# A change to a kernel

A Trainium2 kernel in Tile for eight cores. Each change is traced through the code before it is run; then its result is given, and at the end why.

## The inputs

From the reference program:

~~~python
kernel_name = 'mk_adaln_d1_jaxref_r4_faec64'
~~~

The reference program's inputs, by name, type and shape, before any split over the cores:

~~~text
L0_attn_x: bfloat16 [4, 1024, 1024]
L0_attn_wq_w: bfloat16 [1024, 1024]
L0_attn_wq_b: bfloat16 [1024]
L0_attn_wk_w: bfloat16 [1024, 256]
L0_attn_wk_b: bfloat16 [256]
L0_attn_wv_w: bfloat16 [1024, 256]
L0_attn_wv_b: bfloat16 [256]
L0_attn_wo_w: bfloat16 [1024, 1024]
L0_attn_wo_b: bfloat16 [1024]
L0_ffn_router_w: bfloat16 [4, 1024]
L0_ffn_A: bfloat16 [4, 16, 1024]
L0_ffn_B: bfloat16 [4, 1024, 16]
L0_c: bfloat16 [4, 1024]
L0_wmod: bfloat16 [1024, 6144]
~~~

## The kernel

This version passes the check below. Parts that the changes do not touch are left out, as marked.

~~~python
import contextlib
import math
import numpy as np
import concourse.bass as bass
import concourse.tile as tile
from concourse import mybir
from concourse.libnrt import PhysicalAddress, get_dma_mask_from_physical, logical_to_physical_core_id
F32 = mybir.dt.float32
F16 = mybir.dt.float16
BF16 = mybir.dt.bfloat16
ALU = mybir.AluOpType
AF = mybir.ActivationFunctionType
AX = mybir.AxisListType
PSUM = bass.MemoryType.PSUM
# ... lines 15 to 17 left out
UNITS = 4
# ... lines 19 to 30 left out
LIGHT = 0.5
LARGE, SMALL, NONE = range(3)
class Jobs:
    def __init__(self):
        self.queue, self.now, self.held, self.closed = [], 0, None, False
    def add(self, name, gen, *behind, kind=LARGE):
        self.queue.append([name, gen, 0, kind, behind])
# ... lines 38 to 74 left out
    def finish(self, name):
        while any(j[0] == name for j in self.queue):
            self.advance(self.held or next(j for j in self.queue if j[0] == name))
    def drain(self):
        while self.queue:
            self.now += 1
            for job in list(self.queue):
                if job in self.queue and self.may_run(job):
                    self.advance(job)
                    while self.held:
                        self.advance(job)
def kernel(tc, ins, outs):
# ... lines 87 to 89 left out
    bq, bk, bv, bo = (ins["L0_attn_w%s_b" % k] for k in "qkvo")
    router, A, B = ins["L0_ffn_router_w"], ins["L0_ffn_A"], ins["L0_ffn_B"]
    out = outs[0][:, :, :].rearrange("b s d -> (b s) d")
    groups = [list(range(8))]
    pool_only = [mybir.EngineType.Pool]
    pid = nc.partition_id()
    batch = pid // 2
    def after(inst, *earlier):
        for e in earlier:
            tc.add_manual_dep(inst.ins, e.ins.name, SYNC_DEP, reason="keeps the DMA queues free for the exchange")
    with (
        tc.sbuf_pool(name="cst", bufs=1) as cst,
        tc.sbuf_pool(name="wrk", bufs=3) as wrk,
        tc.sbuf_pool(name="ppool", bufs=12) as ppool,
        tc.tile_pool(name="psO", bufs=1, space=PSUM) as psO,
        tc.tile_pool(name="psM", bufs=1, space=PSUM) as psM,
        tc.tile_pool(name="dram", bufs=1, space=bass.MemoryType.DRAM) as dram,
        contextlib.ExitStack() as stack,
    ):
        early_cm = tc.tile_pool(name="psE", bufs=6, space=PSUM)
        psE = early_cm.__enter__()
        nc.scalar.preload_act_table_set("natural_log_exp_and_others")
        csb = cst.tile([32, 128], BF16, name="csb")
        nc.sync.dma_start(csb[:], cin[:, :].rearrange("b (c p) -> (b c) p", p=128))
        ident_d = nc.inline_tensor(np.eye(128, dtype=np.float32))
        identf = cst.tile([128, 128], F32, name="identf")
# ... lines 116 to 138 stand in the diff
        mallB = cst.tile([128, 8, 16], F32, name="mallB")
        KT = [cst.tile([128, 2, 512], F16, name="KT%d" % k) for k in range(2)]
        V = [[cst.tile([128, 4, 4, 33], F16, name="V%d%d" % (k, i)) for i in range(2)] for k in range(2)]
        land = dram.tile([3, 8, 128, 1024], BF16, name="land")
# ... lines 143 to 154 stand in the diff
        sil = cst.tile([32, 128], F32, name="sil")
        nc.vector.tensor_scalar(sil[:], csb[:], -80.0, -1.0, ALU.max, ALU.mult)
        nc.scalar.activation(sil[:], sil[:], AF.Exp)
        nc.scalar.activation(sil[:], sil[:], AF.Ln, bias=1.0)
        nc.scalar.activation(sil[:], sil[:], AF.Exp, scale=-1.0)
        ident = cst.tile([128, 128], F16, name="ident")
        nc.vector.tensor_copy(ident[:], identf[:])
        identb = cst.tile([128, 128], BF16, name="identb")
        nc.vector.tensor_copy(identb[:], identf[:])
        silh = cst.tile([32, 128], F16, name="silh")
        nc.vector.tensor_mul(silh[:], sil[:], csb[:])
        tp = psM.tile([128, 32], F16, tag="m", name="tp")
        nc.tensor.transpose(tp[:], silh[:], ident[0:32, 0:32])
        silT = cst.tile([128, 4, 8], F16, name="silT")
        modA = cst.tile([128, 16], F32, name="modA")
        modB = cst.tile([128, 32], F32, name="modB")
        def modulation(wm, nb, mall, sem, mod):
            mps = psM.tile([128, nb, 4], F32, tag="m", name="mps")
# ... lines 173 to 178 left out
            yield
            mloc = cst.tile([128, nb * 4], F32, name="mloc%d" % nb)
            evacs["mod%d" % nb] = nc.vector.tensor_copy(mloc[:], mps[:].rearrange("p j b -> p (j b)"))
            inc = cc.remote_dma_broadcast_einops(mall[:], mloc[:], remote_sem=sem, repeat="R p f -> S p R f")
            cc.wait_inc(sem, inc, acquire=[mall[:]])
            yield
            nc.vector.tensor_copy(
                mod[:], mall[:].rearrange("p r (j b) -> p (r j) b", b=4)[:, :, bass.ds(batch, 1)].rearrange("p n b -> p (n b)")
            )
            yield
        evacs = {}
        sa, ca = modA[:, 0:8], modA[:, 8:16]
        ga, sb, cb, gb = (modB[:, 8 * v : 8 * v + 8] for v in range(4))
        first_mod = modulation(wmA, 2, mallA, s_mod[0], modA)
        hT = [cst.tile([128, 512], F16, name="hT%d" % c) for c in range(8)]
        xh = cst.tile([128, 4, 1024], F16, name="xh", tag="xh_osb")
        tps = [psE.tile([128, 2, 512], F16, tag="e", name="tps%d" % k) for k in range(4)]
        warm = psO.tile([128, 512], F32, tag="o", name="warm")
        stats = [cst.tile([128, 12], F32, name="st%d" % t) for t in range(4)]
        mvs = [cst.tile([128, 4], F32, name="mv%d" % t) for t in range(4)]
        def ln_stats(t):
            nc.vector.bn_stats(stats[t][:, 0:6], xs[:, t, 0:512])
            nc.vector.bn_stats(stats[t][:, 6:12], xs[:, t, 512:1024])
            nc.vector.bn_aggr(mvs[t][:, 0:2], stats[t][:])
            nc.scalar.activation(mvs[t][:, 2:3], mvs[t][:, 1:2], AF.Ln, bias=epsv[:])
            nc.scalar.activation(mvs[t][:, 2:3], mvs[t][:, 2:3], AF.Exp, scale=-0.5)
        def ln_apply(t, on_act):
            mean, rstd, nmr = mvs[t][:, 0:1], mvs[t][:, 2:3], mvs[t][:, 3:4]
            if on_act:
                nc.vector.scalar_tensor_tensor(nmr, mean, -1.0, rstd, ALU.mult, ALU.mult)
                nc.scalar.activation(xh[:, t], xs[:, t], AF.Identity, bias=nmr, scale=rstd)
            else:
                nc.vector.tensor_scalar(xh[:, t], xs[:, t], mean, rstd, ALU.subtract, ALU.mult)
        def turn(t):
            for c in range(8):
                nc.tensor.transpose(tps[c // 2][:, c % 2, t * 128 : (t + 1) * 128], xh[:, t, c * 128 : (c + 1) * 128], ident[:])
# ... lines 215 to 222 stand in the diff
        ln_stats(1)
        ln_apply(0, True)
        next(first_mod)
        next(first_mod)
        ln_apply(1, True)
        turn(0)
        ln_stats(2)
        turn(1)
# ... lines 231 to 237 stand in the diff
        nc.vector.tensor_scalar_add(ca, ca, 1.0)
        ln_apply(3, False)
        turn(3)
        for c in (0, 2, 1, 3, 4, 6, 5, 7):
            src = tps[c // 2][:, c % 2]
            if c // 2 % 2 == 0:
                nc.vector.tensor_scalar(hT[c][:], src, ca[:, c : c + 1], sa[:, c : c + 1], ALU.mult, ALU.add)
            else:
# ... lines 246 to 252 stand in the diff
            nc.gpsimd.memset(V[0][i][:, :, :, 32:33], 1.0)
        QT = cst.tile([128, 8, 512], F16, name="QT")
        wqg = wqs[:].rearrange("p c (i j f d) -> p c i f j d", i=2, j=4, f=4)
        def send_pair(dst, src, sem):
            for arm in tc.SwitchCoreId(pool_only):
                to, n = _peer(arm, (arm.logical % 8) ^ 1)
                assert n == ENGINES_SAME
                cc.remote_dma(dst, src, remote_sem=sem, **to)
            cc.wait_inc(sem, ENGINES_SAME, acquire=[dst])
        def k_proj(i, pool, tag, split=(2, 5)):
            ps = pool.tile([128, 512], F32, tag=tag, name="kps")
            for n, c in enumerate((0, 2, 1, 3, 4, 6, 5, 7)):
                nc.tensor.matmul(ps[:], wks[:, c, i * 128 : (i + 1) * 128], hT[c][:], start=(n == 0), stop=(n == 7))
                if n in split:
                    yield 3.0, 0, True, LARGE
            if i == 0:
                for h in range(2):
                    nc.scalar.activation(KT[0][:, 0, 256 * h : 256 * h + 256], ps[:, 256 * h : 256 * h + 256], AF.Identity, bias=bcol[:, 8:9])
            else:
                nc.vector.tensor_scalar_add(KT[0][:, 1], ps[:], bcol[:, 9:10])
            send_pair(KT[1][:, i], KT[0][:, i], s_k[i])
            yield 2.0, 0, False, NONE
        ordered = {}
        def q_order(g):
            wqp = wrk.tile([128, 8, 128], BF16, name="wqp", tag="wqp", bufs=2)
            nc.vector.tensor_copy(wqp[:].rearrange("p c (j d) -> p c j d", d=32), wqg[:, :, g // 4, g % 4])
            return wqp
        def q_proj(g, pool, tag, split=(2, 5)):
            wqp = ordered.pop(g) if g in ordered else q_order(g)
            ps = pool.tile([128, 512], F32, tag=tag, name="qps")
            for c in range(8):
                nc.tensor.matmul(ps[:], wqp[:, c], hT[c][:], start=(c == 0), stop=(c == 7))
                if c in split:
                    yield 3.0, 0, True, LARGE
            halves = (0, 256, 512) if g == 0 else (0, 512)
            for lo, hi in zip(halves, halves[1:]):
                nc.vector.tensor_scalar_add(QT[:, g, lo:hi], ps[:, lo:hi], bcol[:, g : g + 1])
            yield 2.0, 0, False, NONE
            if g < 7:
                ordered[g + 1] = q_order(g + 1)
            yield 0.0, 0, False, NONE
        def v_proj(i, pool, tag):
            ps = pool.tile([128, 4, 4, 32], F32, tag=tag, name="vps")
            for t in range(4):
                for c in range(8):
                    nc.tensor.matmul(
                        ps[:, t].rearrange("p j d -> p (j d)"), hT[c][:, t * 128 : (t + 1) * 128], wvs[:, c, i * 128 : (i + 1) * 128],
                        start=(c == 0), stop=(c == 7),
                    )
                if t in ((1, 2) if i else (1,)):
                    yield 3.0, 0, True, LARGE
            evacs["v%d" % i] = nc.vector.tensor_add(
                V[0][i][:, :, :, 0:32], ps[:],
                bvb[:, i * 128 : (i + 1) * 128].rearrange("p (j d) -> p j d", d=32).unsqueeze(1).to_broadcast([128, 4, 4, 32]),
            )
            send_pair(V[1][i][:], V[0][i][:], s_v[i])
            yield 2.0, 0, False, NONE
        ordered[0] = q_order(0)
        for gen in (k_proj(0, psE, "e"), q_proj(0, psE, "e")):
            for _ in gen:
                pass
        early_cm.__exit__(None, None, None)
        psS = stack.enter_context(tc.tile_pool(name="psS", bufs=3, space=PSUM, reuse_waits="tile"))
# ... lines 316 to 330 stand in the diff
            after(nc.sync.dma_start(arows[0:64, :], A[:, :, :].rearrange("e r d -> (e r) d")), evacs["mod4"])
            after(nc.sync.dma_start(arows[64:68, :], router[:, :]), evacs["mod4"])
            for e in range(4):
                after(nc.sync.dma_start(bsb[:, :, e], B[e].rearrange("(c p) r -> p c r", p=128)), evacs["mod4"])
        wog = wos[:].bitcast(F16)
        gabc = cst.tile([128, 1024], F16, name="gabc")
        gw = cst.tile([128, 1024], F32, name="gw")
        ART = cst.tile([128, 8, 68], F16, name="ART")
        ARM = cst.tile([128, 8, 68], F16, name="ARM")
        abias = cst.tile([128, 68], F32, name="abias")
        bg = cst.tile([128, 8, 64], F16, name="bg")
        BG = cst.tile([64, 1024], F16, name="BG")
# ... lines 343 to 348 stand in the diff
            next(mod)
            yield 1.0, 0, False, NONE
            late_loads()
# ... lines 352 to 363 stand in the diff
        def gates():
            for hf in range(2):
                ps = psM.tile([128, 512], F32, tag="m", name="gps")
                for k in range(4):
                    c = hf * 4 + k
# ... lines 369 to 375 stand in the diff
        def ffn_weights():
            for hf in range(2):
                ps = psM.tile([128, 4, 68], BF16, tag="m", name="aps")
                for k in range(4):
                    c = hf * 4 + k
                    nc.tensor.transpose(ps[:, k], arows[:, c * 128 : (c + 1) * 128], identb[0:68, 0:68])
                nc.vector.tensor_copy(ART[:, hf * 4 : hf * 4 + 4], ps[:])
                for k in range(4):
# ... lines 384 to 389 stand in the diff
            nc.vector.tensor_copy(abias[:], ps[:])
            yield 1.0, 1, False, NONE
            for c in range(8):
                nc.vector.tensor_scalar(bg[:, c], bsb[:, c].rearrange("p e r -> p (e r)"), gb[:, c : c + 1], 4.0, ALU.mult, ALU.mult)
            yield 1.0, 1, False, LARGE
            ps = psM.tile([64, 8, 128], F16, tag="m", name="bgps")
            for c in range(8):
# ... lines 397 to 402 stand in the diff
        def bank(shape, dtype, name):
            pool, tag = (psS, "s") if late else (psM, "m")
            return pool.tile(shape, dtype, tag=tag, name=name)
        denoms = cst.tile([128, 4, 8, 4], F32, name="denoms")
        ones = cst.tile([128, 1], F32, name="ones")
        nc.gpsimd.memset(ones[:], 1.0)
        count = cst.tile([128, 1], F32, name="count")
        low = cst.tile([128, 128], F32, name="low")
        def share_count():
            r = denoms[:].rearrange("p t g j -> p (t g j)")
            nc.vector.tensor_scalar(low[:], r, SAFE[0], None, ALU.is_ge)
            nc.vector.scalar_tensor_tensor(low[:], r, SAFE[1], low[:], ALU.is_le, ALU.mult, accum_out=count[:])
            inc = cc.remote_dma_broadcast_einops(counts[:], count[:], remote_sem=s_count, repeat="R p f -> S p R f")
            cc.wait_inc(s_count, inc, acquire=[counts[:]])
        def out_of_range(engines):
            ps = bank([1, 8], F32, "cps")
            nc.tensor.matmul(ps[:], ones[:], counts[:].rearrange("p r f -> p (r f)"), start=True, stop=True)
# ... lines 420 to 422 left out
            nc.vector.tensor_scalar(bad[:], total[:], -1.0, 8.0 * 128 * 128, ALU.mult, ALU.add)
            return nc.values_load(
                bad[0:1, 0:1], engines=engines, min_val=0, max_val=8 * 128 * 128,
                skip_runtime_bounds_check_because="it counts some of that many reciprocals",
            )
        def exact(t, g):
            i = g // 4
            for j in range(4):
                rows = slice(32 * j, 32 * j + 32)
                m = wrk.tile([128, 4], F32, name="m", tag="m4", bufs=1)
                pe = wrk.tile([128, 8, 128], BF16, name="pe", tag="pe", bufs=1)
                pT = wrk.tile([128, 8, 128], BF16, name="pT", tag="pT", bufs=1)
                s2 = [bank([128, 512], F32, "s2") for _ in range(2)]
                for k in range(2):
                    nc.tensor.matmul(s2[k][:], QT[rows, g, t * 128 : (t + 1) * 128], KT[k][rows, i, :], start=True, stop=True)
                    nc.vector.reduce_max(m[:, k : k + 1], s2[k][:], axis=AX.X)
                nc.vector.tensor_max(m[:, 2:3], m[:, 0:1], m[:, 1:2])
                nc.vector.tensor_scalar_mul(m[:, 3:4], m[:, 2:3], -scale)
                for k in range(2):
                    nc.scalar.activation(pe[:, 4 * k : 4 * k + 4].rearrange("p a b -> p (a b)"), s2[k][:], AF.Exp, bias=m[:, 3:4], scale=scale)
# ... lines 443 to 457 left out
        def scores(units):
# ... lines 459 to 470 left out
            for h in range(2):
                pt = ppool.tile([128, 2, 512], BF16, tag="p", name="pt")
                nc.scalar.activation(pt[:], sp[h][:], AF.Exp, bias=EXP_SHIFT, scale=scale)
                for u in range(2):
                    ptiles[units[2 * h + u]] = pt[:, u]
        def pv(unit):
            ch, g, kg, j = unit
            kts, tiles = blocks(unit)
            n, t0 = len(tiles), tiles[0]
            whole = 8 * n
            left = pv_left.setdefault((ch, g), whole)
            if left == whole:
                otile[0] = psO.tile([128, n, 4, 33], F32, tag="o", name="ot")
            ot, pt = otile[0], ptiles.pop(unit)
            for k, kt in enumerate(kts):
                for t in range(n):
                    nc.tensor.matmul(
                        ot[:, t, j, :], pt[:, (k * n + t) * 128 : (k * n + t + 1) * 128], V[kt // 4][g // 4][:, kt % 4, j, :],
                        start=(left == whole and k == 0 and t == 0),
                        stop=(left == 1 and k == len(kts) - 1 and t == n - 1),
                    )
            pv_left[ch, g] = left - 1
            if left > 1:
                return False
            den = denoms[:, t0 : t0 + n, g, :].unsqueeze(3)
            nc.vector.tensor_scalar_max(den, ot[:, :, :, 32:33], 1e-37)
            rl = wrk.tile([128, n, 4, 1], F32, name="rl", tag="rl")
            nc.vector.reciprocal(rl[:], den)
            nc.vector.tensor_mul(
                osb[:, t0 : t0 + n, g * 128 : (g + 1) * 128].rearrange("p t (j d) -> p t j d", d=32),
                ot[:, :, :, 0:32], rl[:].to_broadcast([128, n, 4, 32]),
            )
            if (ch, g) in ((2, 3), (2, 5)):
                jobs.add("turn%d" % g, turn_last(range(4) if g == 3 else range(4, 6)), "gates")
            for t in tiles:
                for k, (lo, hi) in enumerate(PARTS[t]):
                    if hi == g + 1:
                        jobs.add("part%d%d" % (t, k), project(t, lo, hi), "gates", "part%d%d" % (t, k - 1))
                        if hi == 8:
                            jobs.add("tail%d" % t, tail(t), "ffn", "part%d%d" % (t, k), kind=NONE)
# ... lines 511 to 517 stand in the diff
            n = hi - lo
            if lo == 0 and t in x1s:
                nc.vector.tensor_add(x1s[t][:], xs[:, t], gw[:])
            elif lo == 0:
                start_residual(t)
            x1 = x1s[t]
            ps = bank([128, n, 128], F16, "otp")
            oT = wrk.tile([128, 4, 128], F16, name="oT", tag="oT")
            for c in range(n):
                nc.tensor.transpose(ps[:, c], osb[:, t, (lo + c) * 128 : (lo + c + 1) * 128], ident[:])
            if late:
                nc.scalar.copy(oT[:, 0:n], ps[:])
            else:
                nc.vector.tensor_copy(oT[:, 0:n], ps[:])
            yield n / 4, 1, False, LARGE
            for nh in range(2):
                cols = slice(nh * 512, (nh + 1) * 512)
                ps = bank([128, 512], F32, "wops")
                for c in range(n):
                    nc.tensor.matmul(ps[:], oT[:, c], wog[:, lo + c, cols], start=(c == 0), stop=(c == n - 1))
                    if c == 1 and n > 2:
                        yield 1.5, 0, True, LARGE
                nc.vector.tensor_add(x1[:, cols], ps[:], x1[:, cols])
                if hi == 8:
                    if not late:
                        yield 2.0, 0, False, NONE
                    nc.vector.bn_stats(sts[t][:, nh], x1[:, cols])
                yield 2.0, 0, False, LARGE
        oT3 = cst.tile([128, 8, 128], F16, name="oT3")
        turned = set()
        def turn_last(gs):
            ps = bank([128, len(gs), 128], F16, "otp")
# ... lines 550 to 571 stand in the diff
            rstd = wrk.tile([128, 1], F32, name="rstd2", tag="rstd2")
# ... lines 573 to 594 stand in the diff
                nc.tensor.matmul(ps[:], hT2[:, c], ARM[:, c], start=(c == 0), stop=(c == 7))
            ml = wrk.tile([128, 72], F32, name="ml", tag="ml")
            nc.vector.memset(ml[:, 68:72], -3.0e38)
# ... lines 598 to 603 stand in the diff
            yield 0.0, 1, False, NONE
            ex = wrk.tile([128, 4], F32, name="ex", tag="ex")
            nc.scalar.activation(ex[:], ml[:, 64:68], AF.Exp, bias=nm[:])
            yield 0.0, 1, False, NONE
            gt = wrk.tile([128, 4, 1], F32, name="gt", tag="gt")
            gs = wrk.tile([128, 1], F32, name="gs", tag="gs")
            nc.vector.scalar_tensor_tensor(
                gt[:].rearrange("p e o -> p (e o)"), ml[:, 64:68], top[:, 1:2], ex[:], ALU.is_ge, ALU.mult, accum_out=gs[:]
            )
            nc.vector.reciprocal(gs[:], gs[:])
            mg = wrk.tile([128, 4, 16], F16, name="mg", tag="mg")
            nc.vector.scalar_tensor_tensor(
                mg[:], ml[:, 0:64].rearrange("p (e r) -> p e r", r=16), gs[:], gt[:].to_broadcast([128, 4, 16]), ALU.mult, ALU.mult
            )
            yield 0.0, 1, False, SMALL
            ps = bank([64, 128], F16, "mgps")
# ... lines 620 to 636 stand in the diff
            sem = s_y[t + (nh or 0)]
            whole = land[t] if nh is None else last[:, nh]
            for arm in tc.SwitchCoreId(pool_only):
                rank = arm.logical % 8
                if rank == 0:
                    cc.wait_inc(sem, 3 * ENGINES_SAME + 4 * ENGINES_CROSS, acquire=[whole])
                else:
                    to, n = _peer(arm, 0)
                    assert n == (ENGINES_SAME if rank < 4 else ENGINES_CROSS)
                    dst = land[t, rank] if nh is None else last[:, nh, rank]
                    cc.remote_dma(dst, ysb[:, t, cols], remote_sem=sem, **to)
            with tc.If(pid == 0):
                nc.sync.dma_start(ov[t, :, 0, cols], ysb[:, t, cols])
                if nh is None:
                    nc.sync.dma_start(ov[t, :, 1:8], land[t, 1:8].rearrange("r p d -> p r d"))
                else:
                    nc.sync.dma_start(ov[t, :, 1:4, cols], last[:, nh, 1:4])
                    nc.scalar.dma_start(ov[t, :, 4:8, cols], last[:, nh, 4:8])
        def send_again():
            for arm in tc.SwitchCoreId(pool_only):
                rank = arm.logical % 8
                if rank == 0:
                    cc.wait_inc(s_again, 4 * (3 * ENGINES_SAME + 4 * ENGINES_CROSS), acquire=[again[:]])
                else:
                    to, n = _peer(arm, 0)
                    for t in range(4):
                        cc.remote_dma(again[t, rank], ysb[:, t], remote_sem=s_again, **to)
            with tc.If(pid == 0):
                for t in range(4):
                    nc.scalar.dma_start(ov[t, :, 0], ysb[:, t])
                    nc.scalar.dma_start(ov[t, :, 1:8], again[t, 1:8].rearrange("r p d -> p r d"))
        jobs = Jobs()
        jobs.add("q1", q_proj(1, psM, "m", (3,)))
        jobs.add("v0", v_proj(0, psO, "o"))
        jobs.add("middle", middle_loads(), "v0", kind=NONE)
        for g in (2, 3):
            jobs.add("q%d" % g, q_proj(g, psM, "m"))
        jobs.add("k1", k_proj(1, psM, "m"))
        jobs.add("v1", v_proj(1, psM, "m"))
        jobs.add("mod", second_modulation(), "v1")
        jobs.add("q4", q_proj(4, psM, "m"), "v1")
        jobs.add("gates", gates(), "mod")
        jobs.add("q5", q_proj(5, psM, "m"), "q4")
# ... lines 680 to 689 stand in the diff
                if g >= 4:
                    jobs.finish("k1")
            scores(step)
            values_first, group_end = jobs.closed and not group_end, False
            if not values_first:
                jobs.first_slot(4.0 if n < 4 else 3.0)
            if n >= 4:
                jobs.finish("v0")
                for _ in range(8 if jobs.spent <= 1 and not values_first else 5):
                    if not units or units[0] not in done:
                        break
                    if units[0][1] == 4:
                        jobs.finish("v1")
                    if group_end := pv(units.pop(0)):
                        break
# ... lines 705 to 726 stand in the diff
                    exact(t, g)
                for gen in (project(t, 0, 4), project(t, 4, 8), tail(t, redo=True)):
                    for _ in gen:
                        pass
            send_again()
~~~

## The check

Each version is built for the chip and then run in the instruction-level simulator with its race detector on. The run must end, and the outputs must be finite and agree with the reference within bounds. A version can fail by a data race, a semaphore race, a deadlock, NaN or inf, wrong values, a read of memory that it has not written, or a refusal by the build. The simulator fills memory that was never written with NaN and refuses most reads of bytes that still belong to an earlier tile. Tile gives a tile its slot at its first write; tiles of one tag take their slots in the order in which the code first writes them, while other ready work may be reordered; a deadlock over slots is found when the kernel is built.

## Change 1, to the kernel above

~~~diff
--- before.py
+++ after.py
@@ -116,23 +116,24 @@
         nc.scalar.dma_start(identf[:], ident_d[:])
         xs = cst.tile([128, 4, 1024], BF16, name="xs")
         xrows = x[0].rearrange("(t p) d -> p t d", p=128)
-        wmA = cst.tile([128, 8, 256], BF16, name="wmA")
-        wmB = cst.tile([128, 8, 512], BF16, name="wmB")
+        wmA = cst.tile([128, 8, 256], BF16, name="wmA", tag="wmA")
+        wmB = cst.tile([128, 8, 512], BF16, name="wmB", tag="wmB")
         wmv = wmod[:, :].rearrange("(c p) n -> p c n", p=128)
         for t in range(2):
             nc.sync.dma_start(xs[:, t], xrows[:, t])
         nc.sync.dma_start(wmA[:], wmv[:, :, bass.ds(pid * 256, 256)])
         for t in range(2, 4):
             nc.sync.dma_start(xs[:, t], xrows[:, t])
-        wks = cst.tile([128, 8, 256], BF16, name="wks")
+        wks = cst.tile([128, 8, 256], BF16, name="wks", tag="wks")
         nc.sync.dma_start(wks[:], wk[:, :].rearrange("(c p) n -> p c n", p=128))
-        brow = cst.tile([10, 128], BF16, name="brow")
+        brow = cst.tile([18, 128], BF16, name="brow")
         for i in range(2):
             nc.gpsimd.dma_start(
                 brow[4 * i : 4 * i + 4, :].rearrange("g (j d) -> g j d", j=4),
                 bq[512 * i : 512 * i + 512].rearrange("(j f d) -> f j d", j=4, f=4),
             )
         nc.gpsimd.dma_start(brow[8:10, :], bk[:].rearrange("(g p) -> g p", p=128))
+        nc.gpsimd.dma_start(brow[10:18, :], bo[:].rearrange("(g p) -> g p", p=128))
         bvb = cst.tile([128, 256], BF16, name="bvb")
         nc.gpsimd.dma_start(bvb[:], bv[:].unsqueeze(0).to_broadcast([128, 256]))
         mallA = cst.tile([128, 8, 8], F32, name="mallA")
@@ -143,12 +144,13 @@
         again = dram.tile([4, 8, 128, 1024], BF16, name="again")
         counts = cst.tile([128, 8, 1], F32, name="counts")
         last = cst.tile([128, 2, 8, 512], BF16, name="last")
+        W2all = cst.tile([128, 8, 4, 68], F16, name="W2all")
         cc = stack.enter_context(tc.collective(
-            replica_groups=groups, sems=13,
-            shared_outs=[mallA[:], mallB[:], KT[1][:], V[1][0][:], V[1][1][:], land[:], last[:], again[:], counts[:]],
+            replica_groups=groups, sems=14,
+            shared_outs=[mallA[:], mallB[:], KT[1][:], V[1][0][:], V[1][1][:], land[:], last[:], again[:], counts[:], W2all[:]],
         ))
         s_mod, s_k, s_v, s_y = cc.sems[0:2], cc.sems[2:4], cc.sems[4:6], cc.sems[6:11]
-        s_count, s_again = cc.sems[11:13]
+        s_count, s_again, s_w2 = cc.sems[11:14]
         stack.enter_context(tc.manual_schedule(engines=set(IN_ORDER)))
         epsv = cst.tile([128, 1], F32, name="epsv")
         nc.vector.memset(epsv[:], 1e-5)
@@ -215,8 +217,8 @@
         def warm_up(t, n):
             for k in range(n):
                 nc.tensor.matmul(warm[:], identb[:], xs[:, t, 0:512], start=True, stop=True)
-        bps = psM.tile([128, 10], BF16, tag="m", name="bps")
-        bcol = cst.tile([128, 10], F32, name="bcol")
+        bps = psM.tile([128, 18], BF16, tag="m", name="bps")
+        bcol = cst.tile([128, 18], F32, name="bcol")
         ln_stats(0)
         nc.vector.tensor_copy(silT[:].rearrange("p b c -> p (b c)"), tp[:])
         warm_up(0, 5)
@@ -231,7 +233,7 @@
         ln_stats(3)
         ln_apply(2, False)
         warm_up(1, 1)
-        nc.tensor.transpose(bps[:], brow[:], identb[0:10, 0:10])
+        nc.tensor.transpose(bps[:], brow[:], identb[0:18, 0:18])
         nc.vector.tensor_copy(bcol[:], bps[:])
         turn(2)
         next(first_mod)
@@ -246,7 +248,7 @@
                 nc.scalar.activation(hT[c][:], src, AF.Identity, bias=sa[:, c : c + 1], scale=ca[:, c : c + 1])
         wqs = cst.tile([128, 8, 1024], BF16, name="wqs")
         wqv = wq[:, :].rearrange("(c p) n -> p c n", p=128)
-        wvs = cst.tile([128, 8, 256], BF16, name="wvs")
+        wvs = cst.tile([128, 8, 256], BF16, name="wvs", tag="wvs")
         after(nc.sync.dma_start(wqs[:, :, 0:512], wqv[:, :, 0:512]), evacs["mod2"])
         after(nc.sync.dma_start(wvs[:], wv[:, :].rearrange("(c p) n -> p c n", p=128)), evacs["mod2"])
         for i in range(2):
@@ -316,15 +318,18 @@
         wos = cst.tile([128, 8, 1024], BF16, name="wos")
         arows = cst.tile([68, 1024], BF16, name="arows")
         bsb = cst.tile([128, 8, 4, 16], BF16, name="bsb")
-        bob = cst.tile([128, 1024], BF16, name="bob")
         def middle_loads():
             after(nc.sync.dma_start(wqs[:, :, 512:1024], wqv[:, :, 512:1024]), evacs["v0"])
             after(nc.sync.dma_start(wmB[:], wmv[:, :, bass.ds(2048 + pid * 512, 512)]), evacs["v0"])
             yield 0.0, 0, False, NONE
         def late_loads():
+            bob = shared["bob"] = cst.tile([128, 1024], BF16, name="bob", tag="wvs")
+            wown = shared["wown"] = cst.tile([128, 1024], BF16, name="wown", tag="wks")
             first = nc.sync.dma_start(bob[:], bo[:].unsqueeze(0).to_broadcast([128, 1024]))
             after(first, evacs["mod4"])
             wov = wo[:, :].rearrange("(cc j f d) n -> j d cc f n", cc=2, j=4, f=4)
+            for j in range(4):
+                after(nc.sync.dma_start(wown[32 * j : 32 * j + 32, :], wov[j, :, bass.ds(pid // 4, 1), bass.ds(pid % 4, 1)].rearrange("d a b n -> d (a b n)")), evacs["mod4"])
             for j in range(4):
                 for i in range(2):
                     after(nc.sync.dma_start(wos[32 * j : 32 * j + 32, 4 * i : 4 * i + 4], wov[j, :, i]), evacs["mod4"])
@@ -343,6 +348,16 @@
         gah = cst.tile([128, 8], F16, name="gah")
         sbh = cst.tile([128, 8], F16, name="sbh")
         sgn = cst.tile([128, 8], F32, name="sgn")
+        gall = cst.tile([128, 8, 4], F32, name="gall")
+        sgall = cst.tile([128, 8, 4], F32, name="sgall")
+        W2 = cst.tile([128, 8, 68], F16, name="W2")
+        w2own = cst.tile([128, 4, 68], F16, name="w2own")
+        gwc = cst.tile([128, 8], F16, name="gwc")
+        gwh = cst.tile([128, 1024], F16, name="gwh")
+        one = cst.tile([128, 1], F16, name="one")
+        nc.gpsimd.memset(one[:], 1.0)
+        base = cst.tile([128, 2, 68], F32, name="base")
+        shared = {}
         def second_modulation():
             mod = modulation(wmB, 4, mallB, s_mod[1], modB)
             next(mod)
@@ -352,12 +367,17 @@
             yield 0.0, 4, False, NONE
             next(mod)
             nc.gpsimd.tensor_scalar_add(cb, cb, 1.0)
-            for g_ in (ga, gb):
-                nc.gpsimd.tensor_scalar(sgn[:], g_, 0.0, 2.0, ALU.is_ge, ALU.mult)
-                nc.gpsimd.tensor_scalar_add(sgn[:], sgn[:], -1.0)
-                nc.gpsimd.tensor_mul(g_, g_, sgn[:])
+            every = mallB[:].rearrange("p r (j b) -> p (r j) b", b=4)
+            nc.gpsimd.tensor_copy(gall[:], every[:, 0:8])
+            for g_, sg in ((ga, sgn[:]), (gb, sgn[:]), (gall[:], sgall[:])):
+                nc.gpsimd.tensor_scalar(sg, g_, 0.0, 2.0, ALU.is_ge, ALU.mult)
+                nc.gpsimd.tensor_scalar_add(sg, sg, -1.0)
+                nc.gpsimd.tensor_mul(g_, g_, sg)
                 nc.gpsimd.tensor_scalar_max(g_, g_, 0.25)
-                nc.gpsimd.tensor_mul(g_, g_, sgn[:])
+                nc.gpsimd.tensor_mul(g_, g_, sg)
+            nc.gpsimd.tensor_mul(gwc[:], ga, bcol[:, 10:18])
+            nc.gpsimd.tensor_scalar_add(sgall[:], every[:, 16:24], 1.0)
+            nc.gpsimd.tensor_mul(gall[:], gall[:], sgall[:])
             nc.gpsimd.tensor_copy(gah[:], ga)
             nc.gpsimd.tensor_copy(sbh[:], sb)
             yield 0.0, 1, False, NONE
@@ -369,7 +389,8 @@
                     nc.tensor.matmul(ps[:, k * 128 : (k + 1) * 128], gah[:, c : c + 1].to_broadcast([128, 128]), ident[:], start=True, stop=True)
                 nc.vector.tensor_copy(gabc[:, hf * 512 : (hf + 1) * 512], ps[:])
                 yield 1.0, 1, False, NONE if hf else LARGE
-            nc.gpsimd.tensor_mul(gw[:], bob[:], gabc[:])
+            nc.gpsimd.tensor_mul(gw[:], shared["bob"][:], gabc[:])
+            nc.gpsimd.tensor_copy(gwh[:], gw[:])
             for c in range(8):
                 nc.vector.tensor_mul(wog[:, c], wos[:, c], gabc[:])
                 yield 0.0, 1, False, NONE
@@ -384,6 +405,10 @@
                     c = hf * 4 + k
                     nc.vector.tensor_scalar_mul(ARM[:, c], ART[:, c], cb[:, c : c + 1])
                 yield 1.0, 1, False, LARGE
+            ARG = shared["ARG"] = cst.tile([128, 8, 4, 68], F16, name="ARG", tag="wmB")
+            nc.gpsimd.tensor_mul(
+                ARG[:], ART[:].unsqueeze(2).to_broadcast([128, 8, 4, 68]), gall[:].unsqueeze(3).to_broadcast([128, 8, 4, 68])
+            )
             ps = psM.tile([128, 68], F32, tag="m", name="abps")
             for c in range(8):
                 nc.tensor.matmul(ps[:], sbh[:, c : c + 1].to_broadcast([128, 128]), ART[:, c], start=(c == 0), stop=(c == 7))
@@ -397,6 +422,38 @@
                 nc.tensor.transpose(ps[:, c], bg[:, c], ident[:])
             nc.vector.tensor_copy(BG[:], ps[:].rearrange("p c q -> p (c q)"))
             yield 2.0, 1, False, NONE
+        def output_to_router():
+            ARG, woT = shared["ARG"], cst.tile([128, 8, 128], BF16, name="woT", tag="wmA")
+            ps = psM.tile([128, 8, 128], BF16, tag="m", name="wtp")
+            for c in range(8):
+                nc.tensor.transpose(ps[:, c], shared["wown"][:, c * 128 : (c + 1) * 128], identb[:])
+            nc.vector.tensor_copy(woT[:], ps[:])
+            yield 2.0, 1, False, LARGE
+            ps = psM.tile([128, 272], F32, tag="m", name="w2ps")
+            for c in range(8):
+                nc.tensor.matmul(ps[:], woT[:, c], ARG[:, c].rearrange("p b n -> p (b n)"), start=(c == 0), stop=(c == 7))
+            nc.vector.tensor_copy(w2own[:].rearrange("p b n -> p (b n)"), ps[:])
+            w2all = W2all[:].rearrange("p r b n -> p r (b n)")
+            inc = cc.remote_dma_broadcast_einops(w2all, w2own[:].rearrange("p b n -> p (b n)"), remote_sem=s_w2, repeat="R p f -> S p R f")
+            cc.wait_inc(s_w2, inc, acquire=[w2all])
+            yield 2.0, 5, False, NONE
+            nc.vector.tensor_copy(W2[:], W2all[:, :, bass.ds(batch, 1)].rearrange("p r a n -> p r (a n)"))
+            yield 0.0, 0, False, NONE
+        def residual_to_router():
+            xT3 = cst.tile([128, 8, 128], BF16, name="xT3", tag="wmA")
+            ps = psM.tile([128, 8, 128], BF16, tag="m", name="xtp")
+            for c in range(8):
+                nc.tensor.transpose(ps[:, c], xs[:, 3, c * 128 : (c + 1) * 128], identb[:])
+            nc.vector.tensor_copy(xT3[:], ps[:])
+            yield 2.0, 1, False, SMALL
+            ps = psM.tile([128, 2, 68], F32, tag="m", name="bsps")
+            for c in range(8):
+                nc.tensor.matmul(ps[:, 0], xT3[:, c], ARM[:, c], start=(c == 0), stop=False)
+                nc.tensor.matmul(ps[:, 0], gwc[:, c : c + 1].to_broadcast([128, 128]), ARM[:, c], start=False, stop=(c == 7))
+            for c in range(8):
+                nc.tensor.matmul(ps[:, 1], one[:].to_broadcast([128, 128]), ARM[:, c], start=(c == 0), stop=(c == 7))
+            nc.vector.tensor_copy(base[:], ps[:])
+            yield 2.0, 0, False, NONE
         scale = 1.0 / math.sqrt(32.0)
         osb = cst.tile([128, 4, 1024], F16, name="osb", tag="xh_osb")
         late, x1s, sts = {}, {}, {}
@@ -511,7 +568,7 @@
             return True
         ysb = cst.tile([128, 4, 1024], BF16, name="ysb")
         def start_residual(t):
-            x1s[t] = wrk.tile([128, 1024], F32, name="x1", tag="x1", bufs=4)
+            x1s[t] = wrk.tile([128, 1024], F32, name="x1", tag="x1", bufs=3)
             sts[t] = wrk.tile([128, 2, 6], F32, name="st2", tag="st2", bufs=4)
             nc.gpsimd.tensor_add(x1s[t][:], xs[:, t], gw[:])
         def project(t, lo, hi):
@@ -550,22 +607,24 @@
             for k, g in enumerate(gs):
                 nc.tensor.transpose(ps[:, k], osb[:, 3, g * 128 : (g + 1) * 128], ident[:])
             dst = oT3[:, gs[0] : gs[-1] + 1]
-            if gs[-1] == 7:
-                nc.scalar.copy(dst, ps[:])
-            else:
-                nc.vector.tensor_copy(dst, ps[:])
+            nc.vector.tensor_copy(dst, ps[:])
             turned.update(gs)
             yield 1.0, 0, False, NONE
-            if 0 in gs:
-                start_residual(3)
-        def project_last(acc, g):
-            if g not in turned:
-                for _ in turn_last(range(g, g + 1)):
-                    pass
-            for nh in range(2):
-                nc.tensor.matmul(acc[:, nh], oT3[:, g], wog[:, g, nh * 512 : (nh + 1) * 512], start=(g == 0), stop=(g == 7))
+        def add_last(nh, gs):
+            cols = slice(nh * 512, (nh + 1) * 512)
+            for g in gs:
+                if g < 0:
+                    nc.tensor.matmul(acc[nh], identb[:], xs[:, 3, cols], start=True, stop=False)
+                    nc.tensor.matmul(acc[nh], ident[:], gwh[:, cols], start=False, stop=False)
+                else:
+                    nc.tensor.matmul(acc[nh], oT3[:, g], wog[:, g, cols], start=False, stop=(g == 7))
+        def mid_last(raw, gs):
+            for g in gs:
+                if g < 0:
+                    nc.tensor.matmul(raw, identf[:], base[:, 0], start=True, stop=False)
+                else:
+                    nc.tensor.matmul(raw, oT3[:, g], W2[:, g], start=False, stop=(g == 7))
         def tail(t, redo=False):
-            final = t == 3 and not redo
             x1 = x1s[t]
             mv = wrk.tile([128, 2], F32, name="mv2", tag="mv2")
             nc.vector.bn_aggr(mv[:], sts[t][:].rearrange("p a b -> p (a b)"))
@@ -573,22 +632,16 @@
             nc.scalar.activation(rstd[:], mv[:, 1:2], AF.Ln, bias=epsv[:])
             nc.scalar.activation(rstd[:], rstd[:], AF.Exp, scale=-0.5)
             yield 0.0, 1, False, NONE
-            xh2 = wrk.tile([128, 1024], F16, name="xh2", tag="xh2")
+            xh2 = wrk.tile([128, 1024], F16, name="xh2", tag="xh2", bufs=2)
             for nh in range(2):
                 cols = slice(nh * 512, (nh + 1) * 512)
                 (nc.gpsimd if t < 2 and not redo else nc.vector).tensor_scalar(xh2[:, cols], x1[:, cols], mv[:, 0:1], rstd[:], ALU.subtract, ALU.mult)
-            if final:
-                share_count()
             yield 0.0, 2 if t < 2 else 1, False, SMALL
             ps = bank([128, 8, 128], F16, "htp")
-            hT2 = wrk.tile([128, 8, 128], F16, name="hT2", tag="hT2")
+            hT2 = wrk.tile([128, 8, 128], F16, name="hT2", tag="hT2", bufs=2)
             for c in range(8):
                 nc.tensor.transpose(ps[:, c], xh2[:, c * 128 : (c + 1) * 128], ident[:])
-            if final:
-                nc.scalar.copy(hT2[:, 0:4], ps[:, 0:4])
-                nc.vector.tensor_copy(hT2[:, 4:8], ps[:, 4:8])
-            else:
-                nc.vector.tensor_copy(hT2[:], ps[:])
+            nc.vector.tensor_copy(hT2[:], ps[:])
             yield 2.0, 1, False, SMALL
             ps = bank([128, 68], F32, "mips")
             for c in range(8):
@@ -598,6 +651,19 @@
             nc.vector.tensor_add(ml[:, 0:68], ps[:], abias[:])
             top = wrk.tile([128, 8], F32, name="top", tag="top")
             yield LIGHT, 0, False, NONE
+            yield from route(ml, top)
+            mgT = turned_mg.pop()
+            yield LIGHT, 0, False, SMALL
+            for nh in range(2):
+                cols = slice(nh * 512, (nh + 1) * 512)
+                ps = bank([128, 512], F32, "dps")
+                nc.tensor.matmul(ps[:], mgT[:], BG[:, cols], start=True, stop=True)
+                nc.vector.tensor_add(ysb[:, t, cols], ps[:], x1[:, cols])
+                yield 1.0, 1, False, NONE if nh else SMALL
+            if not redo:
+                send(t, None)
+        turned_mg = []
+        def route(ml, top):
             nc.vector.max(top[:], ml[:, 64:72])
             nm = wrk.tile([128, 1], F32, name="nm", tag="nm")
             nc.vector.tensor_scalar_mul(nm[:], top[:, 0:1], -1.0)
@@ -620,17 +686,37 @@
             nc.tensor.transpose(ps[:], mg[:].rearrange("p e r -> p (e r)"), ident[:])
             mgT = wrk.tile([64, 128], F16, name="mgT", tag="mgT")
             nc.vector.tensor_copy(mgT[:], ps[:])
-            yield LIGHT, 0, False, SMALL
+            turned_mg.append(mgT)
+        def tail_last(raw):
+            x1 = cst.tile([128, 2, 512], F32, name="x1l", tag="wmB")
+            y = psS.tile([128, 2, 512], F32, tag="s", name="y")
             for nh in range(2):
-                cols = slice(nh * 512, (nh + 1) * 512)
-                ps = bank([128, 512], F32, "dps")
-                nc.tensor.matmul(ps[:], mgT[:], BG[:, cols], start=True, stop=True)
-                nc.vector.tensor_add(ysb[:, t, cols], ps[:], x1[:, cols])
-                if final:
-                    send(t, nh)
-                yield 1.0, 1, False, NONE if nh else SMALL
-            if not final and not redo:
-                send(t, None)
+                nc.scalar.copy(x1[:, nh], acc[nh])
+                nc.tensor.matmul(y[:, nh], identf[:], x1[:, nh], start=True, stop=False)
+            st = cst.tile([128, 2, 6], F32, name="stl")
+            mv = cst.tile([128, 4], F32, name="mvl")
+            for nh in range(2):
+                nc.vector.bn_stats(st[:, nh], acc[nh])
+            nc.vector.bn_aggr(mv[:, 0:2], st[:].rearrange("p a b -> p (a b)"))
+            nc.scalar.activation(mv[:, 2:3], mv[:, 1:2], AF.Ln, bias=epsv[:])
+            nc.scalar.activation(mv[:, 2:3], mv[:, 2:3], AF.Exp, scale=-0.5)
+            ml = cst.tile([128, 72], F32, name="ml3")
+            top = cst.tile([128, 8], F32, name="top3")
+            corr = cst.tile([128, 68], F32, name="corr3")
+            nc.vector.memset(ml[:, 68:72], -3.0e38)
+            share_count()
+            nc.vector.scalar_tensor_tensor(mv[:, 3:4], mv[:, 0:1], -1.0, mv[:, 2:3], ALU.mult, ALU.mult)
+            nc.vector.scalar_tensor_tensor(corr[:], base[:, 1], mv[:, 3:4], abias[:], ALU.mult, ALU.add)
+            nc.vector.scalar_tensor_tensor(ml[:, 0:68], raw, mv[:, 2:3], corr[:], ALU.mult, ALU.add)
+            for _ in route(ml, top):
+                pass
+            mgT = turned_mg.pop()
+            for nh in range(2):
+                nc.tensor.matmul(y[:, nh], mgT[:], BG[:, nh * 512 : (nh + 1) * 512], start=False, stop=True)
+            nc.scalar.copy(ysb[:, 3, 0:512], y[:, 0])
+            nc.vector.tensor_copy(ysb[:, 3, 512:1024], y[:, 1])
+            for nh in range(2):
+                send(3, nh)
         ov = out.rearrange("(r t p) d -> t p r d", t=4, p=128)
         def send(t, nh):
             cols = slice(0, 1024) if nh is None else slice(nh * 512, (nh + 1) * 512)
@@ -680,10 +766,12 @@
         jobs.add("ffn", ffn_weights(), "mod")
         for g in (6, 7):
             jobs.add("q%d" % g, q_proj(g, psM, "m"), "q%d" % (g - 1))
+        jobs.add("w2", output_to_router(), "ffn")
+        jobs.add("base", residual_to_router(), "w2", kind=SMALL)
         runs = [(0, range(4)), (1, range(2)), (0, range(4, 8)), (1, range(2, 8)), (2, range(8))]
         units = [(ch, g, kg, j) for ch, gs in runs for g in gs for kg in range(2 * len(CHUNKS[ch])) for j in range(4)]
         steps = [units[k : k + UNITS] for k in range(0, len(units), UNITS)]
-        done, group_end = [], False
+        done, group_end, acc, todo = [], False, {}, [range(-1, 2), range(2, 6)]
         for n, step in enumerate(steps):
             for ch, g, kg, j in step:
                 jobs.finish("q%d" % g)
@@ -705,22 +793,41 @@
             if values_first:
                 jobs.first_slot(4.0 if n < 4 else 3.0)
             jobs.second_slot()
+            if n > len(steps) - 4 and not jobs.queue and todo:
+                if not acc:
+                    acc0 = psM.tile([128, 512], F32, tag="m", name="acc0")
+                    acc[0] = acc0[:]
+                add_last(0, todo.pop(0))
             if n:
                 done += steps[n - 1]
-        for name in ("turn3", "turn5"):
-            jobs.finish(name)
+        jobs.drain()
         late["on"] = True
-        acc = psS.tile([128, 2, 512], F32, tag="s", name="acc")
-        for g in range(8):
-            while units and units[0][1] <= g:
-                pv(units.pop(0))
-            project_last(acc, g)
-        for nh in range(2):
-            cols = slice(nh * 512, (nh + 1) * 512)
-            nc.vector.tensor_add(x1s[3][:, cols], acc[:, nh], x1s[3][:, cols])
-            nc.vector.bn_stats(sts[3][:, nh], x1s[3][:, cols])
-        jobs.add("tail3", tail(3), "ffn", kind=NONE)
-        jobs.drain()
+        if not acc:
+            acc0 = psM.tile([128, 512], F32, tag="m", name="acc0")
+            acc[0] = acc0[:]
+        fin = psS.tile([128, 2, 512], F32, tag="s", name="fin")
+        acc[1], raw = fin[:, 0], fin[:, 1, 0:68]
+        while len(units) > UNITS:
+            pv(units.pop(0))
+        for _ in turn_last(range(6, 7)):
+            pass
+        for gs in todo:
+            add_last(0, gs)
+        add_last(1, range(-1, 2))
+        while units:
+            pv(units.pop(0))
+        add_last(1, range(2, 6))
+        mid_last(raw, range(-1, 6))
+        add_last(0, range(6, 7))
+        add_last(1, range(6, 7))
+        mid_last(raw, range(6, 7))
+        for _ in turn_last(range(7, 8)):
+            pass
+        add_last(0, range(7, 8))
+        add_last(1, range(7, 8))
+        mid_last(raw, range(7, 8))
+        tail_last(raw)
+        x1s[3], sts[3] = x1s[0], sts[0]
         with tc.If(out_of_range(mybir.ALL_ENGINES), preferred_fallthrough_block=False):
             for t in range(4):
                 for g in range(8):
~~~

### Trace

1. The hunks in order.
- Tags are added to wmA, wmB and wks. `brow` grows from 10 to 18 rows, with a Pool-queue DMA of `bo` into rows 10..17.
- New shared tile `W2all`; `sems` goes from 13 to 14, adding `s_w2`.
- `bps`/`bcol` widen to 18 columns, and the identity slice to 18.
- wvs gets a tag. `bob` moves into tag wvs, and a new `wown` into tag wks.
- New small cst tiles: gall, sgall, W2, w2own, gwc, gwh, one, base.
- The gate clamp loop also runs over `gall`. `gwh` is added in `gates`. `ARG` (tag wmB) is built in `ffn_weights`.
- New jobs `output_to_router` and `residual_to_router`, with woT and xT3 in tag wmA.
- x1 drops from 4 to 3 bufs; xh2 and hT2 drop to 2.
- `project_last` is replaced by `add_last` and `mid_last`. `route` is split out of `tail`, and `tail_last` is new.
- The end of the step loop and the finish are rewritten around `acc0` (psM), `fin` (psS) and `y` (psS).

2. Bias columns. `brow[10:18]` is row g = bo[128g..128g+127], so after the transpose bcol[p, 10+g] = bo[128g+p]. The transpose takes 18 input partitions and an 18 by 18 identity, and gives 18 bf16 columns. That count is even with unit step, so the Trainium skill's warning on odd counts in 2-byte transposes does not bite. `gwc = ga * bcol[:, 10:18]` matches feature for feature. Closed.

3. Semaphores. `cc.sems[11:14]` holds three names; `s_y` keeps 6..10. `s_w2` is incremented by one broadcast and waited on once, with `acquire=[w2all]`. `W2all` is in `shared_outs`, and its only local read follows the wait. No other increment can satisfy that wait.

4. Slot reuse.
- wmA is 8*256*2 = 4096 B; woT and xT3 are 2048 B each. wmA's reader, `first_mod`, ends in the prologue. "base" stands behind "w2", so xT3 follows woT.
- wks 4096 B to wown 2048 B: could `late_loads` come before k1 has read wks? "mod" is behind "v1" only. Even then the wown DMA merely waits for k1's release; k1's printed inputs (wks, hT, bcol) do not come from that DMA.
- wvs to bob: "mod" is behind "v1", the last reader.
- wmB is 8192 B: ARG is 8*4*68*2 = 4352 B, written in "ffn" behind "mod". x1l (4096 B) comes in `tail_last`, after w2 has read ARG. No cycle appears.

5. Names before use. `shared` gets bob and wown from `late_loads` inside "mod", and ARG in "ffn"; "gates" and "ffn" are behind "mod", and "w2" is behind "ffn". ARM is written in "ffn", before "base". Every producer precedes its reader.

6. Algebra. `every` has 32 rows: 0..7 are ga and 16..23 are cb, as in modB. gall becomes clamped ga * (1+cb) for four batches. wown holds group cc*4+f = pid, since pid//4 is cc and pid%4 is f. woT[n,k] against ARG[n, b, :] gives W2 for that group, and r in W2all is the rank, hence the group. `ds(batch, 1)` picks the core's batch. The logits are rstd*raw - mean*rstd*sum(ARM) + abias: `base[:,1]` is the sum from the `one` matmuls, and `base[:,0]` holds the x and gw*ARM parts. This is the LN followed by the projection, expanded. Closed.

7. PSUM in `bsps`. Both groups share one bank, and the skill says a first_mm clears the whole bank's bits. ps[:,0] stops at c = 7 before ps[:,1] starts, so only bits of finished data are cleared. Inside group 0, the c = 0 start precedes the gwc matmul with start=False. Closed.

8. PSUM at the end. fin is 2*512 fp32 = two banks: acc[1] in the first and raw in the second, so their starts do not meet. y is likewise two banks, one group each, left open while the mgT transpose writes a third tile. psS has three slots: fin, y and mgps fit together. `turn_last(6)` and `turn_last(7)` take transient slots before y is written. In `add_last(1, range(-1,2))` the identb matmul starts the bank and gwh follows without start. Each raw and acc group starts at g = -1 and stops at g = 7. Legal.

9. Does `acc0` block tag "m"? psM has one slot, and `acc0` stays live until `tail_last`. Any later psM tile would wait behind it, and PE would never reach the release. Before `late`, jobs use psM. The guard is `n > len(steps) - 4 and not jobs.queue and todo`. The risk is turn5, added when group (2,5) ends. CHUNKS is left out; the turn and send code points to ch 2 being tile 3 alone, which gives 2 steps per group. Group 5 is then steps len-6 and len-5, and its pv can end at n = len-3, exactly where the guard opens. If that pv runs there, turn5 sits in the queue and keeps the guard shut until it has run.

10. Can pv lag past len-3 with the queue empty? At 5 per trip with a break at group end, 8 units take two trips, which holds pace but never catches up; starting at n = 4 puts it about two trips behind. With an idle queue `jobs.spent <= 1` should allow 8, a whole ch 2 group per trip, so an idle stretch catches up. If the queue stays busy, the guard stays shut and `if not acc` takes acc0 after `jobs.drain()`. A queue emptying late, before pv has caught up, would break this. `first_slot` and `closed` are left out, so this remains possible, not shown.

11. The same pace decides `todo`'s second item, which reads oT3[2..5]. With turn5 run it is written. After the loop, `while len(units) > UNITS` leaves 4 units of group 7, so group 6 is complete before `turn_last(range(6, 7))`, and 7 is turned after `while units`. Closed given step 10.

12. Pool sizes. x1 with 3 bufs: `start_residual` now serves tiles 0..2, and the redo sets `x1s[3] = x1s[0]`, tiles being processed in turn. `turned_mg.pop()` follows `yield from route` with no yield between append and pop, so interleaved tails cannot swap tiles. Space: bob (2048), one x1 (4096), one xh2 (2048) and one hT2 (2048) go, about 10 KB; W2all 4352, gwh 2048, W2 1088, w2own 544, base 544 and smaller ones come, about 9.5 KB. Near neutral.

13. Operands. The new Pool compute instructions touch only SBUF. `raw` is the single PSUM input of its vector instruction. fp32 identf pairs with fp32 base and x1; bf16 with f16 pairs already occur with wks and hT. Tile orders the ACT and VectorE reads of acc banks. `share_count` follows pv's last denoms write.

14. Weighing. No certain fault was met. The riskiest new access is `acc0` in the single psM slot, held by the `not jobs.queue` guard and the catch-up of pv; if it slips, a slot deadlock is the result. The forecast is a pass.

Verdict before the run: it passes the check (chance of passing: 70 in 100).

### Result

The version passed the check.

## Why change 1 passed

A near version deadlocked:

~~~text
concourse.bass_interp.DeadlockException: Deadlock detected!
Tile x1l_6980 (needed by I-6982, InstTensorCopy from kernel.py::694) is waiting for a slot of tag 'x1' of pool 'wrk' (bufs=3); all of that tag's slots are held by x1_3842, x1_3991, x1_4410.
If the tiles on a line above must be live at the same time, raise bufs= for their tag or give some of them another tag.
Core 0, ins I-6983, InstMatmult from kernel.py::695 deadlocked waiting for instruction I-6982, InstTensorCopy from kernel.py::694 to complete in instruction I-6983
Core 0, ins I-6984, InstTensorCopy from kernel.py::694 deadlocked waiting for instruction I-6982, InstTensorCopy from kernel.py::694 to start in instruction I-6984
[cut]
~~~

From that version to this one:

~~~diff
--- before.py
+++ after.py
@@ -689,5 +689,5 @@
             turned_mg.append(mgT)
         def tail_last(raw):
-            x1 = wrk.tile([128, 2, 512], F32, name="x1l", tag="x1", bufs=3)
+            x1 = cst.tile([128, 2, 512], F32, name="x1l", tag="wmB")
             y = psS.tile([128, 2, 512], F32, tag="s", name="y")
             for nh in range(2):
~~~

What separates the two versions is the slot that `tail_last` takes for its copy of the residual. Tag "x1" drops to `bufs=3`, and tiles 0, 1 and 2 take the three slots through `start_residual`. Those tiles stay live past `tail_last`: the redo branch, coming later in the code, runs `project(t, 0, 4)`, which writes `x1s[t]` again, and the tails read it, with `x1s[3], sts[3] = x1s[0], sts[0]` covering t = 3. No slot of "x1" can come free before then.

The near version wrote `x1 = wrk.tile([128, 2, 512], F32, name="x1l", tag="x1", bufs=3)`. The message says x1l waits for tag 'x1' while x1_3842, x1_3991 and x1_4410 hold all slots; I-6982, the first copy from line 694 and so the one into `x1[:, 0]`, cannot start, and the matmul I-6983 waits behind it.

Here the line is `x1 = cst.tile([128, 2, 512], F32, name="x1l", tag="wmB")`. That slot is 8*512*2 = 8192 bytes; x1l needs 2*512*4 = 4096. Its earlier owners are wmB, last read by the second modulation, and ARG, last read by the w2ps matmuls. Both jobs are finished by `jobs.drain()`, before `tail_last`. The rule, from the message and from what the check says of slots, is that a tile needs a slot whose holder's accesses are all over.

On a chip. No chip run of this version is shown, and a pass in the simulator leaves that open.

The trace in hindsight. The forecast was right; step 4 decided it, closing x1l in wmB's slot after ARG's reads. Step 12 is right that `start_residual` serves three tiles and that the redo, taking the tiles in turn, can lend x1s[0] to t = 3. It did not say that x1s[0..2] are all used again under the If, so that no fourth tile may ask for tag "x1". Step 14 names acc0 as the riskiest; the near run failed at x1l instead, and does not measure the risk of acc0.

Step 10 rested on left-out `first_slot` and `closed` and a guess about pace; step 9 on left-out CHUNKS. The pass settles that acc0 did not block the build in this schedule. It leaves how near the pace comes to failing unmeasured (not run).

To carry over. When a change cuts the bufs of a tag and adds a late tile, list every later access to the older tiles, writes and fallback branches included, and check that the new tile's tag has a free slot or a holder whose last access comes earlier.
